# A change to a kernel

A Trainium2 kernel in raw Bass. Each change is traced through the code before it is run; then its result is given, and at the end why.

## The inputs

From the reference program:

~~~python
kernel_name = 'mk_adj_resnorm_d1_adj_r2_e5d22d'
_drawn_inputs = setup_inputs
def setup_inputs(seed: int=0):
    np.random.seed(seed)
    _w = jnp.asarray
    def _rec_inputs():
        import jax
        import jax.numpy as jnp
        _gk = jax.random.key(seed)
        x = 0.0002141 + 1 * jax.random.normal(jax.random.fold_in(_gk, 1), (128, 64, 384), jnp.float32)
        _a = jax.random.bernoulli(jax.random.fold_in(_gk, 2), 0.125, (128, 64, 64))
        _a = jnp.logical_or(_a, jnp.swapaxes(_a, -1, -2))
        _a = jnp.logical_or(_a, jnp.eye(64, dtype=bool))
        adj = _a.astype(jnp.int32)
        return (x, adj)
    x, adj = _rec_inputs()
    def _L0_gnn_setup():
        import jax, jax.numpy as jnp
        import numpy as np
        B, S, HID, DEP, DS, NTYPES = (8, 128, 384, 64, 384, 45)
        NEG = -1000000000.0
        key = jax.random.key(seed)
        ks = jax.random.split(key, 10)
        sc = lambda fan_in: 1.0 / np.sqrt(fan_in)
        return {'h': jax.random.normal(ks[0], (B, S, HID), dtype=jnp.float32), 'dep_type_matrix': jax.random.randint(ks[1], (B, S, S), 0, NTYPES), 'dep_emb_table': jax.random.normal(ks[2], (NTYPES, DEP), dtype=jnp.float32), 'W1_w': jax.random.normal(ks[3], (HID + DEP, DS), dtype=jnp.float32) * sc(HID + DEP), 'W1_b': jnp.zeros((DS,), dtype=jnp.float32), 'W2_w': jax.random.normal(ks[4], (HID + DEP, DS), dtype=jnp.float32) * sc(HID + DEP), 'W2_b': jnp.zeros((DS,), dtype=jnp.float32), 'gcn_w': jax.random.normal(ks[5], (HID, HID), dtype=jnp.float32) * sc(HID), 'gcn_b': jnp.zeros((HID,), dtype=jnp.float32), 'Wo_w': jax.random.normal(ks[6], (DS, HID), dtype=jnp.float32) * sc(DS), 'Wo_b': jnp.zeros((HID,), dtype=jnp.float32)}
    _L0_gnn_all = _L0_gnn_setup()
    _L0_gnn_in = {k: v for k, v in _L0_gnn_all.items() if k in ('dep_emb_table', 'W1_w', 'W1_b', 'W2_w', 'W2_b', 'gcn_w', 'gcn_b', 'Wo_w', 'Wo_b')}
    del _L0_gnn_all
    return {'x': x, 'adj': adj, 'L0_gnn_dep_emb_table': _L0_gnn_in['dep_emb_table'], 'L0_gnn_W1_w': _L0_gnn_in['W1_w'], 'L0_gnn_W1_b': _L0_gnn_in['W1_b'], 'L0_gnn_W2_w': _L0_gnn_in['W2_w'], 'L0_gnn_W2_b': _L0_gnn_in['W2_b'], 'L0_gnn_gcn_w': _L0_gnn_in['gcn_w'], 'L0_gnn_gcn_b': _L0_gnn_in['gcn_b'], 'L0_gnn_Wo_w': _L0_gnn_in['Wo_w'], 'L0_gnn_Wo_b': _L0_gnn_in['Wo_b']}
def setup_inputs(seed=0):
    import zlib
    import numpy as np
    out = dict(_drawn_inputs(seed))
    spreads = {'L0_gnn_W1_b': (0.0, 0.1),
     'L0_gnn_W2_b': (0.0, 0.1),
     'L0_gnn_gcn_b': (0.0, 0.1),
     'L0_gnn_Wo_b': (0.0, 0.1)}
    factors = {}
    for name, (base, spread) in spreads.items():
        noise = np.random.default_rng([zlib.crc32(name.encode()), seed]).standard_normal(out[name].shape)
        drawn = base * np.exp(spread * noise) if base else spread * noise
        out[name] = jnp.asarray(drawn.astype(out[name].dtype))
    for name, factor in factors.items():
        out[name] = (out[name] * factor).astype(out[name].dtype)
    return out
~~~

## The kernel

This version passes the check below. Parts that the changes do not touch are left out, as marked.

~~~python
from contextlib import ExitStack
import concourse.bass as bass
from concourse import mybir
F32 = mybir.dt.float32
F32R = mybir.dt.float32r
I32 = mybir.dt.int32
ALU = mybir.AluOpType
ACT = mybir.ActivationFunctionType
AX_X = mybir.AxisListType.X
AX_XY = mybir.AxisListType.XY
P = 128
NEG = 1.0e9
EPS = 1e-5
WARM_UP = 3
def gnn_layernorm_kernel(nc, x, x_t, adj, adj_t, edge, biases, w1_t, w2_t, gcn_w, wo_w, wo_b, out):
    HID, TOKENS = x_t.shape
    NODES = adj.shape[2]
    EDIM, NTYPES = edge.shape[0], edge.shape[1] - 2 * HID
    C = HID // P
    PAIRS = 4
    GT = PAIRS * P
    GROUPS = TOKENS // GT
    HALVES = PAIRS // 2
    HW = HID + 2
    MIX = PAIRS * NODES
    LAST = GROUPS - 1
# ... lines 27 to 36 left out
    with ExitStack() as ctx:
        def sb(name, shape, dt=F32):
            return ctx.enter_context(nc.sbuf_tensor(name, shape, dt))
        def sem(name):
            return ctx.enter_context(nc.semaphore(name))
        ident = sb("ident", [P, P])
# ... lines 43 to 48 left out
        b1_sb, b2_sb, gb_sb = (bias_sb[:, n * C:(n + 1) * C] for n in range(3))
# ... lines 50 to 61 left out
        wo_hi = sb("wo_hi", [P, C, HID], F32R)
# ... lines 63 to 70 left out
        hg_sb = sb("hg_sb", [P, 2, PAIRS, HID + 1])
        srow = sb("srow", [P, PAIRS])
        rel = sb("rel", [P, PAIRS, NODES])
        nmax = sb("nmax", [P, PAIRS])
        prob = sb("prob", [P, PAIRS, NODES])
        psum_row = sb("psum_row", [P, PAIRS])
        rsum = sb("rsum", [P, PAIRS])
        attn = sb("attn", [P, C, P])
        weights = sb("weights", [P, PAIRS, NODES])
        at_sb = sb("at_sb", [P, MIX])
        hs_sb = sb("hs_sb", [P, C, GT])
        hs_hi = sb("hs_hi", [P, C, GT], F32R)
        hs_lo = sb("hs_lo", [P, C, GT], F32R)
        y_sb = sb("y_sb", [P, 2, PAIRS, HID])
        stats = sb("stats", [P, PAIRS, 6])
        mv = sb("mv", [P, 3 * PAIRS, 2])
        veps = sb("veps", [P, 3 * PAIRS])
        mhalf = sb("mhalf", [P, 3 * PAIRS])
        eps_sb = sb("eps_sb", [P, 3 * PAIRS])
        rstd = sb("rstd", [P, 3 * PAIRS])
# ... lines 91 to 96 left out
        ones = sb("ones", [P, 1])
# ... lines 98 to 109 left out
        banks = ctx.enter_context(nc.psum_tensor("banks", [P, 8, 512], F32))
        bank = [banks[:, i, :] for i in range(8)]
        PROJ_BANK = [bank[4], bank[2], bank[3]]
        MIX_BANK = ((6, 6, 4), (7, 7, 5))
        VALUE_BANK = bank[1:5]
        score = bank[0]
        M_BANK = bank[5:8]
        PROJ0_BANK = bank[5:8]
        C_BANK = bank[3], bank[4]
        edge_loaded = [sem(f"edge_loaded{i}") for i in range(2)]
        emb_ready = sem("emb_ready")
        bias_loaded = sem("bias_loaded")
        w12_loaded = [sem(f"w12_loaded{c}") for c in range(C)]
        gcn_loaded = sem("gcn_loaded")
        wob_loaded = sem("wob_loaded")
        wo_loaded = sem("wo_loaded")
        xt0_loaded = sem("xt0_loaded")
        xt_loaded = [sem(f"xt_loaded{i}") for i in range(2)]
        x_loaded = [sem(f"x_loaded{i}") for i in range(2)]
# ... lines 129 to 132 left out
        rowmax_ready = sem("rowmax_ready")
        rowmax_mm = sem("rowmax_mm")
        allmax_ready = sem("allmax_ready")
        general_ready = sem("general_ready")
        ident_zero = sem("ident_zero")
        ident_ready = sem("ident_ready")
        warm_zero = sem("warm_zero")
        ones_ready = sem("ones_ready")
        c_mm = sem("c_mm")
        c12_sb_ready = sem("c12_sb_ready")
        c2_ready = sem("c2_ready")
        c1_ready = sem("c1_ready")
        xt0_hi = sem("xt0_hi")
        xt0_lo = sem("xt0_lo")
        m_mm = sem("m_mm")
        m_hi_ready = sem("m_hi_ready")
        m_lo_ready = sem("m_lo_ready")
        rk_mm = sem("rk_mm")
        rk_ready = sem("rk_ready")
# ... lines 152 to 163 left out
        hg_ready = sem("hg_ready")
        srow_ready = sem("srow_ready")
        masked = sem("masked")
        expd = sem("expd")
        normed = sem("normed")
        turn_mm = sem("turn_mm")
        at_ready = sem("at_ready")
        mix_begun = sem("mix_begun")
        mix_mm = sem("mix_mm")
        hsr = sem("hsr")
        hshi = sem("hshi")
        hslo = sem("hslo")
        out_mm = sem("out_mm")
        added = sem("added")
        statd = sem("statd")
        aggrd = sem("aggrd")
        veps_ready = sem("veps_ready")
        rstd_ready = sem("rstd_ready")
        y_ready = sem("y_ready")
# ... lines 183 to 213 left out
        def is_general(eng):
            eng.wait_ge(general_ready, 1)
            return eng.value_load(general[0:1, 0:1], min_val=0, max_val=1) > 0
        def f32(ap):
            return ap.bitcast(F32)
        def out_bank(g, q):
            if static(g, LAST - 2) and HALVES <= q:
                return bank[q - 1]
            if static(g, LAST - 1):
                return bank[(3, 1, 2, 3)[q]]
            if static(g, LAST):
                return bank[q + 1]
            return bank[(5, 6, 7, 1)[q]]
        def column(g, q):
            return q + PAIRS * max(g - (LAST - 2), 0) if isinstance(g, int) else q
        def x_home(g, slot):
            if static(g, LAST):
                return xt_sb[:, 0].rearrange("p c t -> p (c t)").rearrange("p (q d) -> p q d", d=HID)
            return x_sb[:, slot]
        def hs_home(g):
            return (xt_hi[:, 0], xt_lo[:, 0]) if static(g, LAST - 1) else (hs_hi, hs_lo)
        def run(eng, body):
            body(0, 0)
            body(1, 1)
            with eng.Fori(0, (GROUPS - 4) // 2) as i:
                body(2 * i + 2, 0)
                body(2 * i + 3, 1)
            body(LAST - 1, 0)
            body(LAST, 1)
        def static(g, n):
            return isinstance(g, int) and g == n
        def before(g, n):
            return not isinstance(g, int) or g < n
        def half(g, slot):
            return g // 2 if isinstance(g, int) else (g - slot) // 2
        STORES = [HALVES * (GROUPS // 2), HALVES * (GROUPS // 2 - 1) + PAIRS]
        block = ctx.enter_context(nc.Block())
        @block.sync
        def _(sp):
            def load_adj(g, slot):
                for e in range(2):
                    sp.dma_start(adj_sb[e * NODES:(e + 1) * NODES, slot], adj_rows[g][e]).then_inc(adj_loaded[slot], 16)
# ... lines 256 to 258 left out
            for c in range(C):
                sp.dma_start(w2t_sb[:, c, 0:HID], w2_t[c * P:(c + 1) * P]).then_inc(w12_loaded[c], 16)
            sp.dma_start(xt_sb[:, 0, :, 0:GT // 2], xt_cols[0][:, :, 0:GT // 2]).then_inc(xt0_loaded, 16)
            sp.dma_start(gcn_sb[:], gcn_w.rearrange("(c p) n -> p c n", p=P)).then_inc(gcn_loaded, 16)
            sp.dma_start(xt_sb[:, 0, :, GT // 2:GT], xt_cols[0][:, :, GT // 2:GT]).then_inc(xt_loaded[0], 16)
            load_adj(0, 0)
            sp.dma_start(xt_sb[:, 1], xt_cols[1]).then_inc(xt_loaded[1], 16)
            sp.dma_start(wob_sb[:], wo_b.to_broadcast([P, HID])).then_inc(wob_loaded, 16)
            sp.dma_start(wo_sb[:], wo_w.rearrange("(c p) n -> p c n", p=P)).then_inc(wo_loaded, 16)
            load_adj(1, 1)
            sp.dma_start(x_sb[:, 0], x_rows[0]).then_inc(x_loaded[0], 16)
            def body(g, par):
                if before(g, GROUPS - 2):
                    sp.wait_ge(score_mm, g + 1)
                    sp.wait_ge(xlo, g + 1)
                    sp.dma_start(xt_sb[:, par], xt_cols[g + 2]).then_inc(xt_loaded[par], 16)
                    sp.wait_ge(masked, 3 * (g + 1))
                    sp.wait_ge(adjmax, g + 1)
                    load_adj(g + 2, par)
                if not static(g, 0):
                    if before(g, LAST - 1):
                        sp.wait_ge(added, PAIRS * g)
                        sp.dma_start(x_sb[:, 1 - par], x_rows[g + 1]).then_inc(x_loaded[1 - par], 16)
                    elif static(g, LAST - 1):
                        sp.wait_ge(score_mm, g + 1)
                        sp.wait_ge(xlo, g + 1)
                        sp.dma_start(x_home(LAST, 1), x_rows[LAST]).then_inc(x_loaded[1], 16)
                    for h in range(HALVES):
                        qs = slice(2 * h, 2 * h + 2)
                        if static(g, LAST - 1) and h == 1:
                            continue
                        if static(g, LAST):
                            if h == 0:
                                sp.wait_ge(y_end, 1)
                                sp.dma_start(out_rows[g - 2][:, 2:4], y_sb[:, par, 2:4]).then_inc(stored[par], 16)
                            sp.wait_ge(y_end, h + 2)
                        else:
                            sp.wait_ge(y_ready, HALVES * (g - 1) + h + 1)
                        sp.dma_start(out_rows[g - 1][:, qs], y_sb[:, 1 - par, qs]).then_inc(stored[1 - par], 16)
            sp.dma_start(x_sb[:, 1], x_rows[1]).then_inc(x_loaded[1], 16)
            run(sp, body)
            for q in range(PAIRS):
                if q < PAIRS - 1:
                    sp.wait_ge(y_end, q + 4)
                else:
                    sp.wait_ge(y_ready, HALVES * (LAST - 1))
                sp.dma_start(out_rows[GROUPS - 1][:, q], y_sb[:, 1, q]).then_inc(stored[1], 16)
            again = is_general(sp)
# ... lines 307 to 320 left out
        def _(pe):
            def three(acc, a_hi, a_lo, b_hi, b_lo, first, last):
                pe.matmul(acc, a_hi, b_hi, start=first, stop=False)
                pe.matmul(acc, a_hi, b_lo, start=False, stop=False)
                return pe.matmul(acc, a_lo, b_hi, start=False, stop=last)
            def proj(g, par, into=PROJ_BANK):
                if not static(g, 0):
                    pe.wait_ge(hg_ready, PAIRS * (g + 1))
                for f in range(C):
                    fs = slice(f * P, (f + 1) * P)
                    for c in range(C):
                        mm = three(into[f][:, 0:GT], m_hi[:, c, fs], m_lo[:, c, fs],
                                   xt_hi[:, par, c, :], xt_lo[:, par, c, :], c == 0, c == C - 1)
                    mm.then_inc(proj_mm, 1)
            def score_stage(g, par):
                pe.wait_ge(gt_ready, C * (g + 1))
                for n in range(PAIRS):
                    for c in range(C):
                        for e in range(2):
                            q, h = HALVES * e + n // 2, n % 2
                            ts = slice(q * P + h * NODES, q * P + (h + 1) * NODES)
                            mm = pe.matmul(score[e * NODES:(e + 1) * NODES, n * NODES:(n + 1) * NODES],
                                           gt_sb[:, c, ts], xt_sb[:, par, c, ts], start=(c == 0), stop=(c == C - 1))
                mm.then_inc(score_mm, 1)
            def value(g, par, q):
                if static(g, 0):
                    if q == 0:
                        pe.wait_ge(xt0_lo, 1)
                    elif q == 2:
                        pe.wait_ge(xlo, 1)
                elif q == 0:
                    pe.wait_ge(xlo, g + 1)
                    if static(g, 1):
                        pe.wait_ge(hg_ready, PAIRS)
                    elif not static(g, 2):
                        pe.wait_ge(added, PAIRS * (g - 2))
                elif q == 3 and not static(g, 1):
                    pe.wait_ge(hshi, C * (g - 1))
                ts = slice(q * P, (q + 1) * P)
                for c in range(C):
                    if static(g, 0) and q == 0:
                        pe.wait_ge(gcn_lo_ready, C + c + 1)
                    mm = three(VALUE_BANK[q][:, 0:HW], xt_hi[:, par, c, ts], xt_lo[:, par, c, ts],
                               gcn_hi[:, c, :], gcn_lo[:, c, :], c == 0, c == C - 1)
                mm.then_inc(value_mm, 1)
            def turned(q):
                at = q % HALVES * P + q // HALVES * NODES
                return slice(at, at + NODES)
            def turn(g):
                pe.wait_ge(normed, 2 * (g + 1))
                for v in range(HALVES):
                    mm = pe.transpose(score[:, v * P:(v + 1) * P],
                                      weights[:, 2 * v:2 * v + 2, :].rearrange("p h n -> p (h n)"), ident[:])
                mm.then_inc(turn_mm, 1)
            def mix(g, par):
                pe.wait_ge(at_ready, g + 1)
                pe.wait_ge(hg_ready, PAIRS * (g + 1))
                if not static(g, LAST):
                    pe.wait_ge(gt_ready, C * (g + 1) + 1)
# ... lines 380 to 382 left out
                def pass_of(*streams):
                    for q in range(PAIRS):
                        for f, h in streams:
                            at = MIX * (f % 2)
                            rows = slice(h * NODES, (h + 1) * NODES)
                            for e in range(2):
                                mm = pe.matmul(
                                    bank[MIX_BANK[h][f]][e * NODES:(e + 1) * NODES, at + q * NODES:at + (q + 1) * NODES],
                                    hg_sb[rows, par, q, f * P + e * NODES:f * P + (e + 1) * NODES],
                                    at_sb[rows, turned(q)], start=True, stop=True)
                    return mm
                pass_of((0, 1), (2, 0))
                pass_of((1, 1), (0, 0))
                pass_of((2, 1), (1, 0)).then_inc(mix_mm, 1)
            def out_high(g, q, c):
                ts = slice(q * P, (q + 1) * P)
                acc = out_bank(g, q)[:, 0:HID]
                pe.matmul(acc, hs_home(g)[0][:, c, ts], wo_hi[:, c, :], start=(c == 0), stop=False)
                pe.matmul(acc, hs_home(g)[0][:, c, ts], wo_lo[:, c, :], start=False, stop=False)
            def out_low(g, q, c):
                ts = slice(q * P, (q + 1) * P)
                mm = pe.matmul(out_bank(g, q)[:, 0:HID], hs_home(g)[1][:, c, ts], wo_hi[:, c, :],
                               start=False, stop=(c == C - 1))
                if c == C - 1:
                    mm.then_inc(out_mm, 1)
            def warm(n):
                for _ in range(n):
                    pe.matmul(VALUE_BANK[0][:, 0:HID], attn[:, 0, :], attn[:, 0:C, :].rearrange("p q n -> p (q n)"),
                              start=True, stop=True)
            pe.wait_ge(warm_zero, 1)
            warm(WARM_UP)
            for n in range(2):
                pe.wait_ge(edge_loaded[n], 16)
# ... lines 416 to 424 left out
                for d in range(C):
                    mm = pe.matmul(M_BANK[d][:, 0:HID + 1], w1t_sb[:, c, d * P:(d + 1) * P], w2t_sb[:, c, :],
                                   start=(c == 0), stop=(c == C - 1))
                    if c == C - 1:
                        mm.then_inc(m_mm, 1)
            def r_stage(d):
                for c in range(C):
                    pe.matmul(score[:, d:d + 1], w2t_sb[:, c, d * P:(d + 1) * P], c1_sb[:, c:c + 1],
                              start=(c == 0), stop=(c == C - 1))
            pe.wait_ge(c1_ready, 1)
            r_stage(0)
            value(0, 0, 0)
            r_stage(1)
            value(0, 0, 1)
            r_stage(2)
            pe.wait_ge(ones_ready, 1)
            pe.wait_ge(c12_sb_ready, 1)
            pe.matmul(score[:, C:2 * C], ones[:].to_broadcast([P, P]), c12_sb[:],
                      start=True, stop=True).then_inc(rk_mm, 1)
            pe.wait_ge(m_lo_ready, C)
            pe.wait_ge(xlo, 1)
# ... lines 446 to 448 left out
            def out(g, qs):
                for q in qs:
                    if q == 0:
                        pe.wait_ge(hslo, C * (g + 1))
                    if static(g, LAST - 2) and q == 2:
                        pe.wait_ge(hg_ready, PAIRS * LAST + 1)
                    elif static(g, LAST - 1) and 0 < q:
                        pe.wait_ge(added, PAIRS * (g - 1) + q + 2)
                    elif q == PAIRS - 1 and before(g, LAST - 2):
                        pe.wait_ge(hg_ready, PAIRS * (g + 2) + 1)
                    for c in range(C):
                        out_high(g, q, c)
                        out_low(g, q, c)
            def out_last(g):
                for c in range(C):
                    pe.wait_ge(hshi, C * g + c + 1)
                    for q in range(2):
                        if c == 0:
                            pe.wait_ge(added, PAIRS * (g - 1) + q + 2)
                        out_high(g, q, c)
                    pe.wait_ge(hslo, C * g + c + 1)
                    for q in range(2):
                        out_low(g, q, c)
                pe.wait_ge(added, PAIRS * g)
                for q in range(2, PAIRS):
                    for c in range(C):
                        out_high(g, q, c)
                        out_low(g, q, c)
            def body(g, par):
                if not static(g, 0):
                    mix(g - 1, 1 - par)
                score_stage(g, par)
                if static(g, LAST):
                    out(g - 2, (2, 3))
                    out(g - 1, (0, 1))
                    turn(g)
                    out(g - 1, (2,))
                    mix(g, par)
                    out(g - 1, (3,))
                    return
                for q in range(PAIRS):
                    value(g + 1, 1 - par, q)
                if static(g, 0):
                    pe.wait_ge(ident_ready, 1)
                else:
                    if static(g, 1):
                        pe.wait_ge(wo_lo_ready, 1)
                    out(g - 1, range(2 if static(g, LAST - 1) else PAIRS))
                turn(g)
                proj(g + 1, 1 - par)
# ... lines 499 to 501 left out
            pe.wait_ge(at_ready, GROUPS)
            pe.transpose(score[0:1, 0:P], row_max[:], ident[:]).then_inc(rowmax_mm, 1)
            with pe.If(is_general(pe)):
                for slot in range(2):
# ... lines 506 to 523 left out
                with pe.Fori(0, TOKENS // P) as n:
# ... lines 525 to 540 left out
                    pe.wait_ge(pair_pick, 6 * n + 3)
                    pe.matmul(score[:, 0:P], pick_r[:], ident[:], start=False, stop=True).then_inc(pair_score_mm, 1)
                    pe.wait_ge(pair_attn, n + 1)
                    pe.transpose(score[:, P:2 * P], attn[:, 0, :], ident[:]).then_inc(pair_turn_mm, 1)
                    pe.wait_ge(pair_at_ready, n + 1)
                    for f in range(C):
# ... lines 547 to 555 left out
        def _(act):
# ... lines 557 to 561 left out
            def split_x(g, slot):
                act.wait_ge(xt_loaded[slot], 16 * (half(g, slot) + 1))
                act.copy(xt_hi[:, slot], xt_sb[:, slot]).then_inc(xhi, 1)
            def project_out(g, chunks=range(C)):
                for f in chunks:
                    act.wait_ge(proj_mm, C * g + f + 1)
                    act.activation(gt_sb[:, f, :], PROJ_BANK[f][:, 0:GT], ACT.Identity,
                                   bias=r_sb[:, f:f + 1]).then_inc(gt_ready, 1)
            def project0_out():
                for f in range(C):
                    act.wait_ge(proj_mm, f + 1)
                    act.activation(gt_sb[:, f, :], PROJ0_BANK[f][:, 0:GT], ACT.Identity,
                                   bias=r_sb[:, f:f + 1]).then_inc(gt_ready, 1)
            def row_terms(g, slot):
                act.wait_ge(hg_ready, PAIRS * (g + 1))
                for e in range(2):
                    for h in range(2):
                        at, of = slice(e * NODES, (e + 1) * NODES), slice(h * NODES, (h + 1) * NODES)
                        a = act.activation(srow[at, h:PAIRS:2], hg_sb[of, slot, HALVES * e:HALVES * (e + 1), HID], ACT.Identity,
                                           bias=k_sb[of, 0:1])
                a.then_inc(srow_ready, 1)
            def normalise_last(g, slot, n, pairs):
                act.wait_ge(nmr_ready, n)
                for q in pairs:
                    at = column(g, q)
                    a = act.activation(y_sb[:, slot, q, :], y_sb[:, slot, q, :], ACT.Identity,
                                       bias=nmr[:, at:at + 1], scale=rstd[:, at:at + 1])
                a.then_inc(y_end, 1)
            act.wait_ge(xt0_loaded, 16)
            act.copy(xt_hi[:, 0, :, 0:GT // 2], xt_sb[:, 0, :, 0:GT // 2]).then_inc(xt0_hi, 1)
            act.wait_ge(gcn_loaded, 16)
            for c in range(C):
                act.copy(gcn_hi[:, c, 0:HID], gcn_sb[:, c, :]).then_inc(gcn_hi_ready, 1)
            for d in range(C):
                act.wait_ge(m_mm, d + 1)
                act.copy(gcn_hi[:, d, HID:HW],
                         M_BANK[d][:, HID:HID + 1].to_broadcast([P, 2])).then_inc(gcn_hi_ready, 1)
            act.wait_ge(xt_loaded[0], 16)
            act.copy(xt_hi[:, 0, :, GT // 2:GT], xt_sb[:, 0, :, GT // 2:GT]).then_inc(xhi, 1)
            for d in range(C):
                act.wait_ge(gcn_lo_ready, C + d + 1)
                act.copy(m_hi[:, d, :], M_BANK[d][:, 0:HID]).then_inc(m_hi_ready, 1)
            split_x(1, 1)
            act.wait_ge(wo_loaded, 16)
            act.copy(wo_hi[:], wo_sb[:]).then_inc(wo_hi_ready, 1)
            act.wait_ge(rk_ready, 2)
            act.wait_ge(bias_loaded, 16)
            project0_out()
            row_terms(0, 0)
            def mixed(f):
                at, b0, b1 = MIX * (f % 2), MIX_BANK[0][f], MIX_BANK[1][f]
                halves = banks[:, b0:b1 + 1, at:at + MIX]
                return halves.rearrange("p h (q n) -> p h q n", n=NODES)
            def by_graph(row):
                return row.rearrange("p (q h n) -> p h q n", h=2, n=NODES)
            def weigh(g):
                act.wait_ge(masked, 3 * (g + 1))
                for q in range(PAIRS):
                    a = act.activation(prob[:, q, :], rel[:, q, :], ACT.Exp, bias=nmax[:, q:q + 1],
                                       accum_out=psum_row[:, q:q + 1])
                a.then_inc(expd, 1)
            def hidden(g):
                act.wait_ge(mix_mm, g + 1)
                for f in range(C):
                    act.activation(by_graph(hs_sb[:, f, :]), mixed(f), ACT.Relu,
                                   bias=gb_sb[:, f:f + 1]).then_inc(hsr, 1)
                    act.activation(by_graph(hs_home(g)[0][:, f, :]), mixed(f), ACT.Relu,
                                   bias=gb_sb[:, f:f + 1]).then_inc(hshi, 1)
            def body(g, par):
                if not static(g, 0):
                    hidden(g - 1)
                weigh(g)
                if before(g, LAST - 1):
                    split_x(g + 2, par)
                if before(g, LAST):
                    row_terms(g + 1, 1 - par)
                act.wait_ge(turn_mm, g + 1)
                act.copy(at_sb[:], score[:, 0:MIX]).then_inc(at_ready, 1)
                if before(g, LAST):
                    project_out(g + 1)
                else:
                    hidden(g)
# ... lines 644 to 656 left out
                    act.wait_ge(pair_mix_mm, n + 1)
                    for f in range(C):
                        a = act.activation(hs_sb[:, f, 0:P], bank[5][:, f * P:(f + 1) * P], ACT.Relu,
                                           bias=gb_sb[:, f:f + 1])
                    a.then_inc(pair_hs_ready, 1)
        @block.vector
        def _(dve):
            def value_out(g, slot, q):
                dve.wait_ge(value_mm, PAIRS * g + q + 1)
                dve.tensor_copy(hg_sb[:, slot, q, :], VALUE_BANK[q][:, 0:HID + 1]).then_inc(hg_ready, 1)
            def add_x(g, slot, q):
                if q == 0:
                    dve.wait_ge(xb, g + 1)
                    dve.wait_ge(stored[slot], 1 + 16 * HALVES * half(g, slot))
                dve.wait_ge(out_mm, PAIRS * g + q + 1)
                dve.tensor_tensor(y_sb[:, slot, q, :], out_bank(g, q)[:, 0:HID], x_home(g, slot)[:, q, :],
                                  ALU.add).then_inc(added, 1)
            def statistics(g, slot, q):
                dve.wait_ge(added, PAIRS * g + q + 1)
                dve.bn_stats(stats[:, q, :], y_sb[:, slot, q, :]).then_inc(statd, 1)
            def residual(g, slot, q):
                add_x(g, slot, q)
                statistics(g, slot, q)
            def moments(g, pairs):
                for q in pairs:
                    a = dve.bn_aggr(mv[:, column(g, q), :], stats[:, q, :])
                a.then_inc(aggrd, 1)
            def normalise(g, slot, n, pairs):
                dve.wait_ge(rstd_ready, HALVES * g + n)
                for q in pairs:
                    at = column(g, q)
                    a = dve.tensor_scalar(y_sb[:, slot, q, :], y_sb[:, slot, q, :], mv[:, at, 0:1], rstd[:, at:at + 1],
                                          ALU.subtract, ALU.mult)
                a.then_inc(y_ready, 1)
            dve.memset(attn[:], 0.0).then_inc(warm_zero, 1)
            dve.memset(ones[:], 1.0).then_inc(ones_ready, 1)
            dve.memset(adj_max[:], 0).then_inc(max_zero, 1)
            dve.wait_ge(edge_loaded[0], 16)
            dve.tensor_copy(emb2_sb, emb1_sb).then_inc(emb_ready, 1)
            dve.wait_ge(bias_loaded, 16)
            dve.wait_ge(c_mm, 1)
            dve.tensor_tensor(w2t_sb[:, :, HID], C_BANK[1][:, 0:C], b2_sb, ALU.add).then_inc(c2_ready, 1)
            dve.tensor_tensor(c2_sb[:], C_BANK[1][:, 0:C], b2_sb, ALU.add).then_inc(c2_ready, 1)
            dve.tensor_tensor(c1_sb[:], C_BANK[0][:, 0:C], b1_sb, ALU.add).then_inc(c1_ready, 1)
            dve.wait_ge(c2_ready, 2)
            dve.wait_ge(c1_ready, 1)
            dve.tensor_tensor(c12_sb[:], c1_sb[:], c2_sb[:], ALU.mult).then_inc(c12_sb_ready, 1)
            halves = [slice(0, GT // 2), slice(GT // 2, GT)]
            dve.wait_ge(xt0_hi, 1)
            dve.tensor_tensor(xt_lo[:, 0, :, halves[0]], xt_sb[:, 0, :, halves[0]], f32(xt_hi[:, 0, :, halves[0]]),
                              ALU.subtract).then_inc(xt0_lo, 1)
            for c in range(C):
                dve.wait_ge(gcn_hi_ready, c + 1)
                dve.tensor_tensor(gcn_lo[:, c, 0:HID], gcn_sb[:, c, :], f32(gcn_hi[:, c, 0:HID]),
                                  ALU.subtract).then_inc(gcn_lo_ready, 1)
            for d in range(C):
                dve.wait_ge(gcn_hi_ready, C + d + 1)
                dve.tensor_tensor(gcn_lo[:, d, HID:HW], M_BANK[d][:, HID:HID + 1].to_broadcast([P, 2]),
                                  f32(gcn_hi[:, d, HID:HW]), ALU.subtract).then_inc(gcn_lo_ready, 1)
            dve.wait_ge(xhi, 1)
            dve.tensor_tensor(xt_lo[:, 0, :, halves[1]], xt_sb[:, 0, :, halves[1]], f32(xt_hi[:, 0, :, halves[1]]),
                              ALU.subtract).then_inc(xlo, 1)
            for d in range(C):
                dve.wait_ge(m_hi_ready, d + 1)
                dve.tensor_tensor(m_lo[:, d, :], M_BANK[d][:, 0:HID], f32(m_hi[:, d, :]),
                                  ALU.subtract).then_inc(m_lo_ready, 1)
            value_out(0, 0, 0)
            value_out(0, 0, 1)
            dve.wait_ge(rk_mm, 1)
            dve.tensor_copy(r_sb[:], score[:, 0:C]).then_inc(rk_ready, 1)
            dve.tensor_reduce(k_sb[:], score[:, C:2 * C], AX_X, ALU.add).then_inc(rk_ready, 1)
            dve.wait_ge(wo_hi_ready, 1)
            dve.tensor_tensor(wo_lo[:], wo_sb[:], f32(wo_hi[:]), ALU.subtract).then_inc(wo_lo_ready, 1)
            for q in range(2, PAIRS):
                value_out(0, 0, q)
            def most(slot):
                dve.tensor_tensor(adj_max[:], adj_max[:], adj_sb[:, slot], ALU.max).then_inc(adjmax, 1)
            def low_half(g, chunks):
                for f in chunks:
                    dve.wait_ge(hsr, C * g + f + 1)
                    dve.wait_ge(hshi, C * g + f + 1)
                    dve.tensor_tensor(hs_home(g)[1][:, f, :], hs_sb[:, f, :], f32(hs_home(g)[0][:, f, :]),
                                      ALU.subtract).then_inc(hslo, 1)
            def body(g, par):
                dve.wait_ge(score_mm, g + 1)
                dve.wait_ge(negm, g + 1)
                dve.wait_ge(srow_ready, g + 1)
                for q in range(PAIRS):
                    a = dve.scalar_tensor_tensor(rel[:, q, :], score[:, q * NODES:(q + 1) * NODES],
                                                 srow[:, q:q + 1], adj_sb[:, par, q, :], ALU.add, ALU.mult)
                a.then_inc(masked, 1)
                dve.wait_ge(masked, 3 * g + 1)
                dve.tensor_tensor(rel[:], rel[:], neg_sb[:, par], ALU.add).then_inc(masked, 1)
                dve.wait_ge(masked, 3 * g + 2)
                dve.tensor_reduce(nmax[:], rel[:], AX_X, ALU.max, negate=True).then_inc(masked, 1)
                if static(g, LAST):
                    add_x(g - 2, par, 2)
                    low_half(g - 1, range(C))
                elif static(g, 0):
                    value_out(1, 1, 0)
                    value_out(1, 1, 1)
                else:
                    value_out(g + 1, 1 - par, 0)
                    low_half(g - 1, range(C))
                    value_out(g + 1, 1 - par, 1)
                dve.wait_ge(expd, g + 1)
                dve.reciprocal(rsum[:], psum_row[:]).then_inc(normed, 1)
                dve.wait_ge(normed, 2 * g + 1)
                dve.tensor_tensor(weights[:], prob[:], rsum[:].rearrange("p (q o) -> p q o", o=1)
                                  .to_broadcast([P, PAIRS, NODES]), ALU.mult).then_inc(normed, 1)
                if static(g, LAST):
                    statistics(g - 2, par, 2)
                    residual(g - 2, par, 3)
# ... lines 770 to 778 left out
                    dve.wait_ge(adjmax, GROUPS)
                    dve.tensor_reduce(row_max[:], adj_max[:], AX_XY, ALU.max).then_inc(rowmax_ready, 1)
                    low_half(g, (0,))
                    add_x(g - 1, 1 - par, 3)
# ... lines 783 to 814 left out
            dve.wait_ge(rowmax_mm, 1)
            dve.tensor_reduce(all_max[:], score[0:1, 0:P], AX_X, ALU.max).then_inc(allmax_ready, 1)
            dve.wait_ge(allmax_ready, 1)
            dve.tensor_scalar(general[:], all_max[:], 1.0, None, ALU.is_gt).then_inc(general_ready, 1)
            normalise(LAST, 1, PAIRS, (PAIRS - 1,))
            with dve.If(is_general(dve)):
# ... lines 821 to 828 left out
                dve.wait_ge(c_all_ready, 1)
                dve.tensor_tensor(c12_all[:], c1_all[:], c2_all[:], ALU.mult).then_inc(c12_ready, 1)
                dve.wait_ge(tables_mm, 1)
                for c in range(C):
                    dve.tensor_copy(u_all[:, c, :], bank[3][:, c * NTYPES:(c + 1) * NTYPES])
                    dve.tensor_copy(r_all[:, c, :], bank[4][:, c * NTYPES:(c + 1) * NTYPES])
                dve.tensor_copy(k_all[:], bank[5][:, 0:NTYPES]).then_inc(tables_ready, 1)
                dve.wait_ge(tables_ready, 1)
                dve.wait_ge(zero_ready, 1)
                dve.wait_ge(kinds_ready, 1)
                def spread(row):
                    return row.rearrange("p (o t) -> p o t", o=1).to_broadcast([P, NODES, NTYPES])
                with dve.Fori(0, TOKENS // P) as n:
# ... lines 842 to 845 left out
                    dve.tensor_copy(xr_sb[:], bank[4][:, 0:NTYPES])
                    dve.tensor_tensor(xu_sb[:], bank[3][:, 0:NTYPES], k_all[:], ALU.add).then_inc(pair_x_ready, 1)
                    dve.wait_ge(pair_adj_loaded, 32 * (n + 1))
                    for side, row in ((1, xr_sb), (0, xu_sb)):
# ... lines 850 to 856 left out
                        dve.wait_ge(pair_pick, done + 1)
                        dve.tensor_tensor(onehot[:], onehot[:], spread(row[:]), ALU.mult).then_inc(pair_pick, 1)
                        dve.wait_ge(pair_pick, done + 2)
                        if side:
# ... lines 861 to 871 left out
                    a.then_inc(pair_rel, 1)
                    dve.tensor_scalar(edges[:], adj_sb[:, 0, 0, :], 0, None, ALU.not_equal).then_inc(pair_rel, 1)
                    dve.wait_ge(pair_rel, 5 * n + 2)
                    dve.tensor_scalar(neg_sb[:, 0, 0, :], edges[:], NEG, -NEG, ALU.mult, ALU.add)
                    dve.tensor_tensor(rel[:, 0, :], rel[:, 0, :], edges[:], ALU.mult).then_inc(pair_rel, 1)
                    dve.wait_ge(pair_rel, 5 * n + 3)
                    dve.tensor_tensor(rel[:, 0, :], rel[:, 0, :], neg_sb[:, 0, 0, :], ALU.add).then_inc(pair_rel, 1)
                    dve.wait_ge(pair_rel, 5 * n + 4)
                    dve.tensor_reduce(nmax[:, 0:1], rel[:, 0, :], AX_X, ALU.max, negate=True).then_inc(pair_rel, 1)
                    dve.wait_ge(pair_exp, n + 1)
                    dve.reciprocal(rsum[:, 0:1], psum_row[:, 0:1]).then_inc(pair_rsum, 1)
# ... lines 883 to 890 left out
                    dve.tensor_tensor(y_sb[:, 0, 0, :], bank[6][:, 0:HID], x_sb[:, 0, 0, :],
                                      ALU.add).then_inc(pair_y, 1)
                    dve.wait_ge(pair_y, 3 * n + 1)
                    dve.tensor_tensor(y_sb[:, 0, 0, :], y_sb[:, 0, 0, :], wob_sb[:], ALU.add).then_inc(pair_y, 1)
                    dve.wait_ge(pair_y, 3 * n + 2)
                    dve.bn_stats(stats[:, 0, :], y_sb[:, 0, 0, :]).then_inc(pair_y, 1)
# ... lines 897 to 900 left out
                    dve.tensor_scalar(y_sb[:, 0, 0, :], y_sb[:, 0, 0, :], mv[:, 0, 0:1], rstd[:, 0:1],
                                      ALU.subtract, ALU.mult).then_inc(pair_y_ready, 1)
        @block.gpsimd
        def _(pool):
            def split_x(g, slot):
                pool.wait_ge(xhi, g + 1)
                pool.tensor_tensor(xt_lo[:, slot], xt_sb[:, slot], f32(xt_hi[:, slot]),
                                   ALU.subtract).then_inc(xlo, 1)
            def mask(g, slot):
                pool.tensor_scalar(neg_sb[:, slot], adj_sb[:, slot], NEG, -NEG, ALU.mult, ALU.add).then_inc(negm, 1)
            def bias_x(g, slot):
                pool.wait_ge(x_loaded[slot], 16 * (half(g, slot) + 1))
                pool.tensor_tensor(x_home(g, slot), x_home(g, slot),
                                   wob_sb[:].rearrange("p (o n) -> p o n", o=1).to_broadcast([P, PAIRS, HID]),
                                   ALU.add).then_inc(xb, 1)
            def inverse_std(g, part, qs):
                n = HALVES * g + part + 1
                qs = slice(column(g, qs.start), column(g, qs.start) + qs.stop - qs.start)
                pool.wait_ge(aggrd, n)
                pool.tensor_tensor(veps[:, qs], mv[:, qs, 1], eps_sb[:, qs], ALU.add).then_inc(veps_ready, 1)
                pool.wait_ge(veps_ready, n)
                pool.tensor_tensor(rstd[:, qs], veps[:, qs], mhalf[:, qs], ALU.pow).then_inc(rstd_ready, 1)
            def shift(g, part, pairs):
                pool.wait_ge(rstd_ready, HALVES * g + part + 1)
                for q in pairs:
                    at = column(g, q)
                    a = pool.tensor_scalar(nmr[:, at:at + 1], mv[:, at, 0:1], rstd[:, at:at + 1], -1.0, ALU.mult, ALU.mult)
                a.then_inc(nmr_ready, 1)
            pool.memset(mhalf[:], -0.5)
            pool.memset(eps_sb[:], EPS)
            pool.iota(kinds[:], pattern=[[1, NTYPES]], base=0, channel_multiplier=0).then_inc(kinds_ready, 1)
            pool.memset(ident[:], 0.0).then_inc(ident_zero, 1)
            pool.wait_ge(ident_zero, 1)
            pool.affine_select(out=ident[:], in_=ident[:], compare_op=ALU.not_equal, fill=1.0, base=0,
                               pattern=[[-1, P]], channel_multiplier=1).then_inc(ident_ready, 1)
            pool.wait_ge(adj_loaded[0], 32)
            mask(0, 0)
# ... lines 938 to 940 left out
            def body(g, par):
                if static(g, LAST):
                    inverse_std(g - 2, 1, slice(2, 4))
                    shift(g - 2, 1, (2, 3))
                    for h in range(HALVES):
                        inverse_std(g - 1, h, slice(2 * h, 2 * h + 2))
                        shift(g - 1, h, (2 * h, 2 * h + 1))
                    return
                pool.wait_ge(normed, 2 * (g + 1))
                pool.wait_ge(adj_loaded[1 - par], 32 * (half(g + 1, 1 - par) + 1))
                bias_x(g, par)
                mask(g + 1, 1 - par)
                if before(g, LAST - 1):
                    split_x(g + 2, par)
                else:
                    bias_x(LAST, 1)
                if not static(g, 0):
                    inverse_std(g - 1, 0, slice(0, 2))
                    if before(g, LAST - 1):
                        inverse_std(g - 1, 1, slice(2, 4))
# ... lines 961 to 965 left out
            with pool.If(is_general(pool)):
                with pool.Fori(0, TOKENS // P) as n:
                    pool.wait_ge(pair_aggr, n + 1)
                    pool.tensor_tensor(veps[:, 0:1], mv[:, 0, 1:2], eps_sb[:, 0:1], ALU.add).then_inc(pair_veps, 1)
                    pool.wait_ge(pair_veps, n + 1)
                    pool.tensor_tensor(rstd[:, 0:1], veps[:, 0:1], mhalf[:, 0:1], ALU.pow).then_inc(pair_rstd, 1)
def kernel(x, adj, L0_gnn_dep_emb_table, L0_gnn_W1_w, L0_gnn_W1_b, L0_gnn_W2_w, L0_gnn_W2_b,
# ... lines 973 to 979 left out
    def columns(b):
        return np.asarray(b).reshape(-1, P).T
# ... lines 982 to 996 left out
    for name, a in laid_out.items():
        a = np.ascontiguousarray(a)
        arrays[f"in_{name}_dram"] = a
        args.append(nc.dram_tensor(f"in_{name}_dram", a.shape, mybir.dt.from_np(a.dtype), kind="ExternalInput").ap())
    out = nc.dram_tensor("out_0_dram", x.shape, F32, kind="ExternalOutput").ap()
# ... lines 1002 to 1005 left out
~~~

## The check

Each version is built for the chip and then run in the instruction-level simulator with its race detector on. The run must end, and the outputs must be finite and agree with the reference within bounds. A version can fail by a data race, a semaphore race, a deadlock, NaN or inf, wrong values, a read of memory that it has not written, or a refusal by the build. The simulator fills memory that was never written with NaN and refuses most reads of bytes that still belong to an earlier tile. The race detector takes semaphore waits and drains, with what follows from them, as order. Queue order serves between TensorE's matmuls and transposes, except in the row-tile case below; on another engine it does not order a compute instruction's write after an earlier compute instruction's read, whatever the distance. It also counts as data races, when nothing orders them, two engines on one PSUM bank and 32-partition quadrant, reads included; two matmuls from different row tiles of one tiling mode into one bank and quadrant; and two Pool instructions in which different Q7 cores both read or both write the same 16 partitions, the cores being counted from each operand's start partition. A wait on an engine's compute instruction covers its earlier compute instructions. Most reads of SBUF or PSUM bytes last written under another tensor's name are refused, padding included.

## Change 1, to the kernel above

~~~diff
--- before.py
+++ after.py
@@ -78,7 +78,9 @@
         attn = sb("attn", [P, C, P])
         weights = sb("weights", [P, PAIRS, NODES])
         at_sb = sb("at_sb", [P, MIX])
-        hs_sb = sb("hs_sb", [P, C, GT])
+        gb_diag = sb("gb_diag", [P, HID])
+        gb_row = sb("gb_row", [P, HID + 1])
+        hs_sb = sb("hs_sb", [P, C, P])
         hs_hi = sb("hs_hi", [P, C, GT], F32R)
         hs_lo = sb("hs_lo", [P, C, GT], F32R)
         y_sb = sb("y_sb", [P, 2, PAIRS, HID])
@@ -116,6 +118,8 @@
         M_BANK = bank[5:8]
         PROJ0_BANK = bank[5:8]
         C_BANK = bank[3], bank[4]
+        GB_BANK = bank[2]
+        BLOCKS = 0, 2, 1
         edge_loaded = [sem(f"edge_loaded{i}") for i in range(2)]
         emb_ready = sem("emb_ready")
         bias_loaded = sem("bias_loaded")
@@ -139,6 +143,9 @@
         warm_zero = sem("warm_zero")
         ones_ready = sem("ones_ready")
         c_mm = sem("c_mm")
+        gb_diag_ready = sem("gb_diag_ready")
+        gb_mm = sem("gb_mm")
+        gb_row_ready = sem("gb_row_ready")
         c12_sb_ready = sem("c12_sb_ready")
         c2_ready = sem("c2_ready")
         c1_ready = sem("c1_ready")
@@ -170,7 +177,6 @@
         at_ready = sem("at_ready")
         mix_begun = sem("mix_begun")
         mix_mm = sem("mix_mm")
-        hsr = sem("hsr")
         hshi = sem("hshi")
         hslo = sem("hslo")
         out_mm = sem("out_mm")
@@ -232,6 +238,12 @@
             return x_sb[:, slot]
         def hs_home(g):
             return (xt_hi[:, 0], xt_lo[:, 0]) if static(g, LAST - 1) else (hs_hi, hs_lo)
+        def mixed(f):
+            at, b0, b1 = MIX * (f % 2), MIX_BANK[0][f], MIX_BANK[1][f]
+            halves = banks[:, b0:b1 + 1, at:at + MIX]
+            return halves.rearrange("p h (q n) -> p h q n", n=NODES)
+        def by_graph(row):
+            return row.rearrange("p (q h n) -> p h q n", h=2, n=NODES)
         def run(eng, body):
             body(0, 0)
             body(1, 1)
@@ -355,7 +367,7 @@
                     elif not static(g, 2):
                         pe.wait_ge(added, PAIRS * (g - 2))
                 elif q == 3 and not static(g, 1):
-                    pe.wait_ge(hshi, C * (g - 1))
+                    pe.wait_ge(hslo, C * (g - 1))
                 ts = slice(q * P, (q + 1) * P)
                 for c in range(C):
                     if static(g, 0) and q == 0:
@@ -397,13 +409,13 @@
             def out_high(g, q, c):
                 ts = slice(q * P, (q + 1) * P)
                 acc = out_bank(g, q)[:, 0:HID]
-                pe.matmul(acc, hs_home(g)[0][:, c, ts], wo_hi[:, c, :], start=(c == 0), stop=False)
+                pe.matmul(acc, hs_home(g)[0][:, c, ts], wo_hi[:, c, :], start=(c == BLOCKS[0]), stop=False)
                 pe.matmul(acc, hs_home(g)[0][:, c, ts], wo_lo[:, c, :], start=False, stop=False)
             def out_low(g, q, c):
                 ts = slice(q * P, (q + 1) * P)
                 mm = pe.matmul(out_bank(g, q)[:, 0:HID], hs_home(g)[1][:, c, ts], wo_hi[:, c, :],
-                               start=False, stop=(c == C - 1))
-                if c == C - 1:
+                               start=False, stop=(c == BLOCKS[-1]))
+                if c == BLOCKS[-1]:
                     mm.then_inc(out_mm, 1)
             def warm(n):
                 for _ in range(n):
@@ -431,6 +443,10 @@
                 for c in range(C):
                     pe.matmul(score[:, d:d + 1], w2t_sb[:, c, d * P:(d + 1) * P], c1_sb[:, c:c + 1],
                               start=(c == 0), stop=(c == C - 1))
+            pe.wait_ge(ones_ready, 1)
+            pe.wait_ge(gb_diag_ready, 1)
+            pe.matmul(GB_BANK[:, 0:HID], ones[:].to_broadcast([P, P]), gb_diag[:],
+                      start=True, stop=True).then_inc(gb_mm, 1)
             pe.wait_ge(c1_ready, 1)
             r_stage(0)
             value(0, 0, 0)
@@ -456,22 +472,22 @@
                         pe.wait_ge(added, PAIRS * (g - 1) + q + 2)
                     elif q == PAIRS - 1 and before(g, LAST - 2):
                         pe.wait_ge(hg_ready, PAIRS * (g + 2) + 1)
-                    for c in range(C):
+                    for c in BLOCKS:
                         out_high(g, q, c)
                         out_low(g, q, c)
             def out_last(g):
-                for c in range(C):
-                    pe.wait_ge(hshi, C * g + c + 1)
+                for n, c in enumerate(BLOCKS):
+                    pe.wait_ge(hshi, C * g + n + 1)
                     for q in range(2):
-                        if c == 0:
+                        if n == 0:
                             pe.wait_ge(added, PAIRS * (g - 1) + q + 2)
                         out_high(g, q, c)
-                    pe.wait_ge(hslo, C * g + c + 1)
+                    pe.wait_ge(hslo, C * g + n + 1)
                     for q in range(2):
                         out_low(g, q, c)
                 pe.wait_ge(added, PAIRS * g)
                 for q in range(2, PAIRS):
-                    for c in range(C):
+                    for c in BLOCKS:
                         out_high(g, q, c)
                         out_low(g, q, c)
             def body(g, par):
@@ -608,12 +624,6 @@
             act.wait_ge(bias_loaded, 16)
             project0_out()
             row_terms(0, 0)
-            def mixed(f):
-                at, b0, b1 = MIX * (f % 2), MIX_BANK[0][f], MIX_BANK[1][f]
-                halves = banks[:, b0:b1 + 1, at:at + MIX]
-                return halves.rearrange("p h (q n) -> p h q n", n=NODES)
-            def by_graph(row):
-                return row.rearrange("p (q h n) -> p h q n", h=2, n=NODES)
             def weigh(g):
                 act.wait_ge(masked, 3 * (g + 1))
                 for q in range(PAIRS):
@@ -622,11 +632,10 @@
                 a.then_inc(expd, 1)
             def hidden(g):
                 act.wait_ge(mix_mm, g + 1)
-                for f in range(C):
-                    act.activation(by_graph(hs_sb[:, f, :]), mixed(f), ACT.Relu,
-                                   bias=gb_sb[:, f:f + 1]).then_inc(hsr, 1)
-                    act.activation(by_graph(hs_home(g)[0][:, f, :]), mixed(f), ACT.Relu,
-                                   bias=gb_sb[:, f:f + 1]).then_inc(hshi, 1)
+                for n, f in enumerate(BLOCKS):
+                    if n == C - 1:
+                        act.wait_ge(hslo, C * g + 1)
+                    act.activation(by_graph(hs_home(g)[0][:, f, :]), mixed(f), ACT.Relu).then_inc(hshi, 1)
             def body(g, par):
                 if not static(g, 0):
                     hidden(g - 1)
@@ -663,7 +672,10 @@
         def _(dve):
             def value_out(g, slot, q):
                 dve.wait_ge(value_mm, PAIRS * g + q + 1)
-                dve.tensor_copy(hg_sb[:, slot, q, :], VALUE_BANK[q][:, 0:HID + 1]).then_inc(hg_ready, 1)
+                if static(g, 0) and q == 0:
+                    dve.wait_ge(gb_row_ready, 1)
+                dve.tensor_tensor(hg_sb[:, slot, q, :], VALUE_BANK[q][:, 0:HID + 1], gb_row[:],
+                                  ALU.add).then_inc(hg_ready, 1)
             def add_x(g, slot, q):
                 if q == 0:
                     dve.wait_ge(xb, g + 1)
@@ -698,6 +710,11 @@
             dve.tensor_tensor(w2t_sb[:, :, HID], C_BANK[1][:, 0:C], b2_sb, ALU.add).then_inc(c2_ready, 1)
             dve.tensor_tensor(c2_sb[:], C_BANK[1][:, 0:C], b2_sb, ALU.add).then_inc(c2_ready, 1)
             dve.tensor_tensor(c1_sb[:], C_BANK[0][:, 0:C], b1_sb, ALU.add).then_inc(c1_ready, 1)
+            dve.memset(gb_row[:, HID:HID + 1], 0.0)
+            dve.wait_ge(ident_ready, 1)
+            for c in range(C):
+                a = dve.tensor_scalar(gb_diag[:, c * P:(c + 1) * P], ident[:], gb_sb[:, c:c + 1], None, ALU.mult)
+            a.then_inc(gb_diag_ready, 1)
             dve.wait_ge(c2_ready, 2)
             dve.wait_ge(c1_ready, 1)
             dve.tensor_tensor(c12_sb[:], c1_sb[:], c2_sb[:], ALU.mult).then_inc(c12_sb_ready, 1)
@@ -720,6 +737,8 @@
                 dve.wait_ge(m_hi_ready, d + 1)
                 dve.tensor_tensor(m_lo[:, d, :], M_BANK[d][:, 0:HID], f32(m_hi[:, d, :]),
                                   ALU.subtract).then_inc(m_lo_ready, 1)
+            dve.wait_ge(gb_mm, 1)
+            dve.tensor_copy(gb_row[:, 0:HID], GB_BANK[:, 0:HID]).then_inc(gb_row_ready, 1)
             value_out(0, 0, 0)
             value_out(0, 0, 1)
             dve.wait_ge(rk_mm, 1)
@@ -731,13 +750,18 @@
                 value_out(0, 0, q)
             def most(slot):
                 dve.tensor_tensor(adj_max[:], adj_max[:], adj_sb[:, slot], ALU.max).then_inc(adjmax, 1)
-            def low_half(g, chunks):
-                for f in chunks:
-                    dve.wait_ge(hsr, C * g + f + 1)
-                    dve.wait_ge(hshi, C * g + f + 1)
-                    dve.tensor_tensor(hs_home(g)[1][:, f, :], hs_sb[:, f, :], f32(hs_home(g)[0][:, f, :]),
-                                      ALU.subtract).then_inc(hslo, 1)
+            def low_half(g, parts):
+                for n in parts:
+                    f = BLOCKS[n]
+                    dve.wait_ge(hshi, C * g + n + 1)
+                    for h in range(HALVES):
+                        a = dve.scalar_tensor_tensor(by_graph(hs_home(g)[1][:, f, :])[:, h], mixed(f)[:, h], 0.0,
+                                                     by_graph(f32(hs_home(g)[0][:, f, :]))[:, h], ALU.max,
+                                                     ALU.subtract)
+                    a.then_inc(hslo, 1)
             def body(g, par):
+                if not static(g, 0):
+                    low_half(g - 1, range(C))
                 dve.wait_ge(score_mm, g + 1)
                 dve.wait_ge(negm, g + 1)
                 dve.wait_ge(srow_ready, g + 1)
@@ -751,13 +775,11 @@
                 dve.tensor_reduce(nmax[:], rel[:], AX_X, ALU.max, negate=True).then_inc(masked, 1)
                 if static(g, LAST):
                     add_x(g - 2, par, 2)
-                    low_half(g - 1, range(C))
                 elif static(g, 0):
                     value_out(1, 1, 0)
                     value_out(1, 1, 1)
                 else:
                     value_out(g + 1, 1 - par, 0)
-                    low_half(g - 1, range(C))
                     value_out(g + 1, 1 - par, 1)
                 dve.wait_ge(expd, g + 1)
                 dve.reciprocal(rsum[:], psum_row[:]).then_inc(normed, 1)
~~~

### Trace

1. Hunks in order.
 - Buffers: adds `gb_diag [P, HID]` and `gb_row [P, HID+1]`; `hs_sb` shrinks from `[P, C, GT]` to `[P, C, P]`.
 - Constants: `GB_BANK = bank[2]`, `BLOCKS = 0, 2, 1`.
 - Semaphores: adds `gb_diag_ready`, `gb_mm`, `gb_row_ready`; removes `hsr`.
 - `mixed` and `by_graph` move to the shared scope.
 - `value` at q==3 waits on `hslo` in place of `hshi`.
 - `out_high`, `out_low`, `out`, `out_last` walk `BLOCKS`.
 - PE prologue: a ones-matmul into `GB_BANK`.
 - ACT `hidden`: one Relu per block, no bias, with an `hslo` wait before the third block.
 - DVE `value_out`: adds `gb_row` during the evacuation.
 - DVE prologue: builds `gb_diag`, later copies `GB_BANK` into `gb_row`.
 - DVE `low_half`: reads PSUM through `mixed`, and moves to the top of `body`.

2. Arithmetic. Is adding the bias to the values equal to adding it after the mix? `weights` is `prob` times `rsum`, so each row sums to 1 and the weighted sum of (h + b) is the weighted sum of h plus b. `gb_diag[p, c*P+j]` is b[c*P+p] on the diagonal only, so ones times it gives b[c*P+j] in every row, the natural column order of `gcn_w`. Column HID must stay untouched for `row_terms`: `dve.memset(gb_row[:, HID:HID + 1], 0.0)` gives 0. Equal up to rounding.

3. First writers. `gb_sb` is covered by `dve.wait_ge(bias_loaded, 16)`, `ident` by `dve.wait_ge(ident_ready, 1)`. The Pool work ahead of that increment has no printed wait on DVE. The memset of column HID has no increment of its own, but `value_out(0, 0, 0)` waits on `gb_row_ready`, raised by a later DVE instruction, and such a wait covers earlier ones. Closed.

4. Operands of the new `scalar_tensor_tensor`. `mixed(f)[:, h]` is [P, 4, 64] in PSUM; both `by_graph(...)[:, h]` views are [P, 4, 64] in SBUF. The Trainium skill (PSUM page) allows a VectorE instruction one tensor input from PSUM, and there is one. The output goes to SBUF. `value_out` likewise has one PSUM input. The result max(mix, 0) − hi is the old low half.

5. ACT against DVE on the mix banks. `mixed(0)` and `mixed(1)` are banks 6 and 7 at columns 0 and 256; `mixed(2)` is banks 4 and 5. For hidden(0): ACT reads 6/7, `hshi` = 1; DVE part 0 reads 6/7 while ACT reads 4/5, `hshi` = 2. Before the third block ACT runs `act.wait_ge(hslo, C * g + 1)`, that is 1, so DVE has left 6/7. DVE part 1 on 4/5 then runs beside ACT on 6/7, and part 2 waits for `hshi` = 3. No bank is shared.

6. PE overwriting the mix banks, now that DVE reads them too. value(2, q=3) in body(1) writes bank 4 after `hslo` >= 3, all of low_half(0). `out(g - 1)` writes banks 5 to 7 after `hslo` >= C*g. `proj` writes bank 4 after that `out` in the queue. mix(g) in body(g+1) comes after body(g)'s `out`. In the last body, mix(LAST) follows `out(g - 1, (0, 1))`, whose q==0 waits `hslo` >= C*LAST. `out_last` reaches bank 4 only after its loop waits for all three `hslo` steps of LAST. Closed.

7. Deadlock from the move? low_half(g-1) needs hidden(g-1), which needs mix(g-1), the first PE work of body(g). In the last body, add_x(LAST-2, 2) now follows low_half(LAST-1), and its matmul `out(g - 2, (2, 3))` is later on PE than mix(LAST-1). ACT's `hslo` wait needs only DVE part 0. No cycle appears in the printed lines; part of `mix` and the tail of the DVE `body` are left out and are not judged.

8. Overwriting `hs_hi` and `hs_lo`. hidden(g) waits `mix_mm` g+1, and PE's mix(g) follows out(g-1), the previous reader. DVE inherits the order through `hshi`. For LAST-1 the home is slot 0 of `xt_hi`/`xt_lo`, whose last matmul readers, value and proj of LAST-1, precede mix(LAST-1). Closed.

9. `GB_BANK`, the remaining place. Its writer is `pe.matmul(GB_BANK[:, 0:HID], ones[:].to_broadcast([P, P]), gb_diag[:], ...)`, which increments `gb_mm`. Its reader is `dve.tensor_copy(gb_row[:, 0:HID], GB_BANK[:, 0:HID])`. Who writes bank 2 next? `VALUE_BANK = bank[1:5]` makes q=0 bank 1 and q=1 bank 2. PE goes on with `pe.wait_ge(c1_ready, 1)`, `r_stage(0)`, `value(0, 0, 0)`, `r_stage(1)`, `value(0, 0, 1)`. The last writes `VALUE_BANK[1][:, 0:HW]`, columns 0 to 385 of bank 2 with `start` on its first matmul, over the 384 columns that DVE has to read.

10. Does any wait put the copy before that write? In `value` for g=0: q=0 waits `xt0_lo` >= 1 and, at c=2, `gcn_lo_ready` >= 6; q=2 waits `xlo`; q=1 waits for nothing. `r_stage` contains no wait. On DVE, the sixth `gcn_lo_ready` increment comes first, then the wait on `xhi`, the second-half `xt_lo` subtract, three `m_lo` subtracts each behind `m_hi_ready`, and only then `dve.wait_ge(gb_mm, 1)` and the copy. The satisfied PE waits therefore all lie before the copy in DVE order. `gb_row_ready` is waited on by DVE alone. PE's next later waits, `ones_ready`, `c12_sb_ready`, `m_lo_ready` and `xlo`, stand after value(0, 0, 1), and none is raised by the copy.

11. Could an indirect chain close it? The copy feeds value_out(0, 0, 0), `hg_ready` and what follows; no PE instruction up to value(0, 0, 1) waits on any of these. PE may thus write bank 2 before or during the DVE read. The PSUM page warns that the hardware neither arbitrates nor stalls such a pair. If PE is early, `gb_row` takes projected values in place of the bias, so finite wrong numbers could follow as well.

12. Weighing. The mix-bank rotation and the moved `low_half` hold where printed. The borrowed bank 2 does not: a TensorE write and a VectorE read of the same bytes have no order, on every schedule and in the prologue, ahead of any output comparison. The forecast is a data race between `value(0, 0, 1)` and the `gb_row` copy, with wrong values only as its consequence.

Verdict before the run: it fails with a data race (chance of passing: 4 in 100).

### Result

The version failed with a data race.

~~~text
PsumBankConflict: PSUM bank conflict (core 0): DVE READ(banks) and the earlier PE WRITE(banks) both use PSUM bank 2, partitions 0-31, and nothing orders them: the earlier instruction is PE instruction #36 and engine DVE is only synchronized with PE instructions through #19.
Prior Instruction I-323 :  PE Matmult out=[dt.float32@banks_set+1024:[[4096, 128], [1, 386]]] in=[dt.float32r@gcn_lo_set:[[1158, 128], [1, 386]], dt.float32r@xt_hi_set+128:[[3072, 128], [1, 128]]] start_tensor_calc=False stop_tensor_calc=False tile_size=(128, 128) tile_position=(0, 0) 
Current Instruction I-1922 : DVE TensorCopy wait:S[gb_mm]>=1 out=[dt.float32@gb_row_set:[[385, 128], [1, 384]]] in=[dt.float32@banks_set+1024:[[4096, 128], [1, 384]]]  update:S[gb_row_ready]++1
~~~

## Trying a fix

Steps 9 to 11 found this fault. PE instruction #36, a write of 386 columns to bank 2, is `value(0, 0, 1)`; the DVE read waiting for `gb_mm` is the 384-column copy into `gb_row`. PE must wait for `gb_row_ready` before that write.

~~~diff
--- before.py
+++ after.py
@@ -452,4 +452,5 @@
             value(0, 0, 0)
             r_stage(1)
+            pe.wait_ge(gb_row_ready, 1)
             value(0, 0, 1)
             r_stage(2)
~~~

The count 1 is raised by the copy alone, so its read of bank 2 ends before the projection write. The new risk is a deadlock, but the copy needs `gb_mm` and the three `m_hi_ready` steps, whose printed predecessors on PE all precede the wait. No count changes. The main doubt is a second fault in the moved `low_half` or the left-out part of `mix`, which the early stop could have hidden; passing is more likely than not. Chance of passing: 77 in 100.

The patched version passed the check.

The run confirms that the `gb_row_ready` wait orders the copy before `value(0, 0, 1)`, without deadlock; the version was not run on a chip. This cures the fault and keeps the change, giving up overlap of that matmul group with the `m_lo` subtracts. "PE must wait for `gb_row_ready`" is too narrow: by the printed lines, the copy could precede the `gcn_lo` subtracts, whose sixth increment `value(0, 0, 0)` awaits.

## Why change 1 failed

Rule, from the check's terms and the Trainium skill's PSUM page: two engines on one bank and quadrant need an order. A semaphore that starts a read orders its producer first, and says nothing of the next writer. Before the change no printed line parked anything in bank 2 ahead of the first value group, so that group needed no wait. A chip is exposed to `PSUM_COLLISION` or lost bias data (not run).

The trace in hindsight. Steps 9 and 10 decided it, and step 11 ruled out an indirect chain.

Step 8 is false in "PE's mix(g) follows out(g-1), the previous reader". For g = LAST-1, `out(g - 2, (2, 3))` in the last body comes after mix(LAST-1), and for g = LAST, `out(g - 1, (3,))` comes after mix(LAST). The closure survives because LAST-1 uses the `xt_hi`/`xt_lo` home, and the last reader of `hs_hi` before mix(LAST) is `out(LAST-2, (2, 3))`.

The patched version keeps the changed mix-bank reads and the moved `low_half`, so the conclusions of steps 5 to 7 are settled for the simulator, including the left-out parts of `mix` and the DVE `body` that step 7 set aside.

To carry over. When a prologue result is parked in a PSUM bank that a later matmul reuses, look for a wait on the PE side that follows the reader; the semaphore that starts the read orders only the producer.
